# A change to a kernel

A Trainium2 kernel in raw Bass. Each change is traced through the code before it is run; then its result is given, and at the end why.

## The inputs

The reference program's inputs, by name, type and shape:

~~~text
x: float32 [2048, 512]
src: int32 [67584]
dst: int32 [67584]
edge_attr_16: float32 [67584, 16]
edge_weight: float32 [67584]
L0_gnn_Wq: float32 [512, 512]
L0_gnn_bq: float32 [512]
L0_gnn_Wk: float32 [512, 512]
L0_gnn_bk: float32 [512]
L0_gnn_Wv: float32 [512, 512]
L0_gnn_bv: float32 [512]
L0_gnn_Wo: float32 [512, 512]
L0_gnn_bo: float32 [512]
L0_gnn_We: float32 [16, 8]
L0_gnn_be: float32 [8]
L1_gnn_W1: float32 [512, 512]
L1_gnn_b1: float32 [512]
L1_gnn_W2: float32 [512, 512]
L1_gnn_b2: float32 [512]
L1_gnn_W3: float32 [512, 512]
L1_gnn_b3: float32 [512]
L2_gnn_W: float32 [512, 512]
L2_gnn_b: float32 [512]
L3_gnn_weight: float32 [512, 512]
~~~

## The kernel

This version passes the check below. Parts that the changes do not touch are left out, as marked.

~~~python
from contextlib import ExitStack
import numpy as np
import concourse.bass as bass
from concourse import mybir
from concourse.alu_op_type import AluOpType as ALU
F32, F32R, BF16, F16 = mybir.dt.float32, mybir.dt.float32r, mybir.dt.bfloat16, mybir.dt.float16
I32, U32 = mybir.dt.int32, mybir.dt.uint32
ACT = mybir.ActivationFunctionType
AX = mybir.AxisListType
P = 128
N = 2048
D = 512
E = 67584
ED = 16
H = 8
HD = D // H
GN = 64
NT = N // P
KT = D // P
NGRAPH = N // GN
PARTS = 3
WHALF = P // 2
HGRAPH = NGRAPH // 2
NUNIT = N // 2
GTILES = NUNIT // P
CPT = GN // GTILES
BATCH = HGRAPH
NBATCH = P // BATCH
EPP = E // P
FIELDS = 3 + H
# ... lines 31 to 37 left out
    def of(self, instruction, by=1):
        instruction.then_inc(self.sem, by)
        self.value += by
        return self, self.value
def wait(engine, *marks):
    for mark in marks:
        if mark is None:
            continue
        if isinstance(mark, list):
            wait(engine, *mark)
            continue
        signals, value = mark
        if signals.seen.get(id(engine), 0) < value:
            engine.wait_ge(signals.sem, value)
            signals.seen[id(engine)] = value
def make_constants(nc, keep):
    pool = nc.gpsimd
    made = Signals(nc, "constants")
    a = made.of(pool.memset(keep["ident"][:], 0.0))
    wait(pool, a)
    a = made.of(pool.affine_select(out=keep["ident"][:], in_=keep["ident"][:], compare_op=ALU.not_equal, fill=1.0, base=0,
                                   pattern=[[-1, P]], channel_multiplier=1))
    exact = {"allow_small_or_imprecise_dtypes": True}
    for half in range(2):
        rows = slice(half * WHALF, (half + 1) * WHALF)
        wait(pool, a)
        a = made.of(pool.iota(keep["d0"][rows], pattern=[[1, CPT], [GN, HGRAPH]], base=half * HGRAPH * GN, channel_multiplier=0, **exact))
        wait(pool, a)
        a = made.of(pool.iota(keep["iota_cnt"][rows], pattern=[[1, CCOLS], [0, BATCH]], base=-half * NT, channel_multiplier=0, **exact))
    wait(pool, a)
    keep["constants"] = made.of(pool.iota(keep["iota_rep"][:], pattern=[[1, P], [0, BATCH]], base=0, channel_multiplier=0, **exact))
def scales_from_moments(nc, by_dve, by_act, moments, rstd, shift):
    dve, act = nc.vector, nc.scalar
    wait(dve, (by_dve, by_dve.value))
    mark = by_dve.of(dve.tensor_scalar(rstd[:], moments[:, :, 1], LN_EPS, None, ALU.add))
    wait(act, mark)
    mark = by_act.of(act.sqrt(rstd[:], rstd[:]))
    wait(dve, mark)
    mark = by_dve.of(dve.reciprocal(rstd[:], rstd[:]))
    wait(dve, mark)
    return by_dve.of(dve.scalar_tensor_tensor(shift[:], moments[:, :, 0], -1.0, rstd[:], ALU.mult, ALU.mult))
def edge_prep(nc, io, keep):
    pe, dve, act, pool, sp = nc.tensor, nc.vector, nc.scalar, nc.gpsimd, nc.sync
    by_pe, by_dve, by_act, by_pool = (Signals(nc, f"prep_{x}") for x in ("pe", "dve", "act", "pool"))
    with ExitStack() as mem:
        sb = lambda *a: mem.enter_context(nc.sbuf_tensor(*a))
        ps = lambda *a: mem.enter_context(nc.psum_tensor(*a))
        attr = sb("attr", [P, EPP * ED], F32)
        rec = sb("rec", [P, EPP, FIELDS], F32)
        src_i = sb("src_i", [P, EPP], I32)
        dst_i = sb("dst_i", [P, EPP], I32)
        dst_next = sb("dst_next", [P, EPP], I32)
        step_f = sb("step_f", [P, EPP], F32)
        graph_i = sb("graph_i", [P, EPP], I32)
        class_i = sb("class_i", [P, EPP], I32)
        graph_key = sb("graph_key", [P, EPP], BF16)
        class_key = sb("class_key", [P, EPP], BF16)
        ew = sb("ew", [P, EPP], F32)
# ... lines 96 to 98 left out
        iota_hist = sb("iota_hist", [P, GN, 66], BF16)
        graph_hot = sb("graph_hot", [P, 2, NGRAPH, 66], BF16)
        class_hot = sb("class_hot", [P, 2, GN, 66], BF16)
        pad = sb("pad", [1, WHALF * FIELDS], F32)
        small = sb("small", [P, 1024], F32)
        small_i = sb("small_i", [P, 160], I32)
        x_part = sb("x_part", [P, 2, 4, D], F32)
        stats = sb("stats0", [P, 8 * NT], F32)
        turn_ps = ps("turn_ps", [P, 2, 512], F32)
        eb_ps = ps("eb_ps", [P, 2, 512], F32)
        hist_ps = ps("hist_ps", [P, 512], F32)
        misc_ps = ps("misc_ps", [P, 512], F32)
        in_src, in_dst, in_attr, in_w, in_we = (Signals(nc, f"in_{x}") for x in ("src", "dst", "attr", "w", "we"))
        got_dst = in_dst.of(sp.dma_start(dst_i[:], io["dst"].rearrange("(p j) -> p j", p=P)), 16)
        last = P - 1
# ... lines 114 to 120 left out
        got_we = in_we.of(sp.dma_start(be_row[:], io["L0_gnn_be"].unsqueeze(0).to_broadcast([P, H])), 16)
        got_attr = in_attr.of(act.dma_start(attr[:], io["edge_attr_16"].rearrange("(p j) f -> p (j f)", p=P)), 16)
# ... lines 123 to 125 left out
        in_next.of(sp.dma_start(dst_next[0:last, :], io["dst"][1:1 + last * EPP].rearrange("(p j) -> p j", p=last)), 16)
        got_next = in_next.of(sp.dma_start(dst_next[last:P, 0:EPP - 1], io["dst"][1 + last * EPP:E].unsqueeze(0)), 16)
        x_view = io["x"].rearrange("(t p) d -> p t d", p=P)
        in_x = [Signals(nc, f"in_x_stats{i}") for i in range(2)]
# ... lines 130 to 137 stand in the diff
        turned_free, eb_free, attr_t_free = [None, None], [None, None], [None, None]
        turned = {}
        rec_view = io["rec_dram"][0:E, :].rearrange("(p j) f -> p j f", p=P)
        def turn_attr(i0):
            s = i0 // per % 2
# ... lines 143 to 149 stand in the diff
            wait(act, t, attr_t_free[s])
            cols = slice(0, len(blocks) * P)
            turned_free[s] = turned[i0] = by_act.of(act.copy(attr_t[:, s, cols], turn_ps[:, s, cols]))
        def edge_bias(i0):
            n = min(8, nblk8 - i0)
            e = (i0 // 8) % 2
            if i0 == 0:
                turn_attr(0)
            wait(pe, got_we, eb_free[e])
            for j0 in range(i0, i0 + n, per):
# ... lines 160 to 162 left out
                for i in range(j0, min(j0 + per, nblk8)):
                    mm = pe.matmul(eb_ps[:, e, (i - i0) * 64:(i - i0 + 1) * 64], attr_t[:, s, (i - j0) * P:(i - j0 + 1) * P],
                                   we_diag[:].rearrange("p h e -> p (h e)"), start=True, stop=True)
                attr_t_free[s] = by_pe.of(mm)
            wait(dve, attr_t_free[s], got_we)
            eb = eb_ps[:, e, 0:n * 64].rearrange("p (b h e) -> p b e h", h=H, e=8)
            out = rec[:, i0 * 8:(i0 + n) * 8, 3:3 + H].rearrange("p (b e) h -> p b e h", e=8)
            eb_free[e] = by_dve.of(dve.tensor_tensor(out, eb, be_row[:].unsqueeze(1).unsqueeze(1).to_broadcast([P, n, 8, H]), ALU.add))
# ... lines 171 to 176 stand in the diff
        wait(dve, p_i)
# ... lines 178 to 192 stand in the diff
            used[c % 2] = by_pe.of(mm)
            if c == 2:
                wait(pool, got_src, got_w, got_dst)
                by_pool.of(pool.tensor_copy(rec[:, :, 0], src_i[:]))
# ... lines 197 to 202 left out
        def norm_part():
            i = parts_seen[0]
            parts_seen[0] += 1
            wait(dve, x_got[i])
            for t in range(4 * i, 4 * i + 4):
                mark = by_dve.of(dve.bn_stats(stats[:, 6 * t:6 * t + 6], x_part[:, i % 2, t % 4]))
            if i + 2 < NT // 4:
                wait(sp, mark)
                x_got.append(in_x[i % 2].of(sp.dma_start(x_part[:, i % 2], x_view[:, 4 * i + 8:4 * i + 12, :]), 16))
            wait(dve, mark)
            for t in range(4 * i, 4 * i + 4):
                by_dve.of(dve.bn_aggr(moments[:, t, :], stats[:, 6 * t:6 * t + 6]))
        def norm_scales():
            while parts_seen[0] < NT // 4:
                norm_part()
            scales_from_moments(nc, by_dve, by_act, moments, keep["rstd"], keep["shift"])
        cnt, ones, base, end, first = (small[0:NGRAPH, i * GN:(i + 1) * GN] for i in range(5))
        low = small[:, 6 * GN:6 * GN + NGRAPH]
# ... lines 221 to 227 stand in the diff
        a = by_dve.of(dve.tensor_reduce(row[0:NGRAPH], cnt, axis=AX.X, op=ALU.add))
        wait(pool, b)
        lowered = by_pool.of(pool.affine_select(out=low[0:NGRAPH], in_=low[0:NGRAPH], compare_op=ALU.is_gt, fill=0.0, base=0,
                                                pattern=[[1, NGRAPH]], channel_multiplier=-1))
        wait(pe, a, lowered)
        c0 = by_pe.of(pe.matmul(misc_ps[0:NGRAPH, 0:1], low[0:NGRAPH], row[0:NGRAPH], start=True, stop=True))
        wait(dve, c0)
        a = by_dve.of(dve.tensor_copy(base[:, 0:1], misc_ps[0:NGRAPH, 0:1]))
        wait(dve, a)
        a = by_dve.of(dve.tensor_tensor_scan(end, ones, cnt, base[:, 0:1], ALU.mult, ALU.add))
        wait(dve, a)
        a = by_dve.of(dve.tensor_tensor(first, end, cnt, ALU.subtract))
        wait(dve, a)
        a = by_dve.of(dve.tensor_scalar(span_i, cnt, float(WHALF - 1), None, ALU.add))
# ... lines 242 to 246 left out
        a = by_dve.of(dve.tensor_reduce(span_max[0:NGRAPH], span_i, axis=AX.X, op=ALU.max))
# ... lines 248 to 257 left out
        b = by_dve.of(dve.tensor_scalar(rounds, span_all, 1.0, -float(E // WHALF), ALU.max, ALU.add))
        wait(dve, a, b)
        a = by_dve.of(dve.tensor_tensor(rounds, rounds, flag, ALU.mult))
# ... lines 261 to 266 stand in the diff
        graph_of = small[0:NGRAPH, 11 * GN:11 * GN + 2 * P].rearrange("p (z n) -> p z n", z=2)
        m0 = by_pool.of(pool.memset(mask, 1.0))
        wait(pool, m0)
        m0 = by_pool.of(pool.affine_select(out=mask, in_=mask, compare_op=ALU.is_ge, fill=0.0, base=0,
                                           pattern=[[0, GTILES], [-HGRAPH, CPT]], channel_multiplier=1))
# ... lines 272 to 277 stand in the diff
        wait(pe, a, b)
        for z in range(2):
            mm = pe.matmul(misc_ps[:, 8 + z * GN:8 + (z + 1) * GN], graph_of[:, z], first, start=True, stop=True)
        spread = by_pe.of(mm)
        wait(dve, spread, masked)
        for z in range(2):
            a = by_dve.of(dve.tensor_tensor(chosen, misc_ps[:, 8 + z * GN:8 + (z + 1) * GN], mask, ALU.mult))
            wait(dve, a)
            a = by_dve.of(dve.tensor_reduce(start_at[:, :, z:z + 1], chosen.rearrange("p (t c) -> p t c", t=GTILES), axis=AX.X, op=ALU.add))
# ... lines 287 to 297 stand in the diff
def build_matrices(nc, io, keep):
    pool = nc.gpsimd
    with ExitStack() as mem:
        sb = lambda *a: mem.enter_context(nc.sbuf_tensor(*a))
        ps = lambda *a: mem.enter_context(nc.psum_tensor(*a))
        place = keep["x"][:].rearrange("p t d -> p (t d)").bitcast(BF16)
        n_src = 2 * P * BATCH
        room = {
            "gathered": sb("gathered", [P, 2, WHALF * FIELDS], F32),
# ... lines 307 to 320 left out
            "turn_ps": ps("turn2_ps", [P, 2, 512], F32),
# ... lines 322 to 326 left out
        first = {n: Signals(nc, f"first_{n}") for n in names}
# ... lines 328 to 330 left out
        build_round(nc, io, keep, room, first, True)
# ... lines 332 to 341 left out
def build_round(nc, io, keep, room, signals, first):
    pe, dve, act, pool, sp = nc.tensor, nc.vector, nc.scalar, nc.gpsimd, nc.sync
    ident, count, bias, starts = keep["ident"], keep["count"], keep["bias"], keep["starts"]
    by_pe, by_dve, by_act, by_pool = (signals[x] for x in ("pe", "dve", "act", "pool"))
# ... lines 346 to 349 left out
    w_slab, w_old, w_new, turn_ps, cnt_ps, w_ps, bias_ps = (
        room[x] for x in ("w_slab", "w_old", "w_new", "turn_ps", "cnt_ps", "w_ps", "bias_ps"))
    dlocal = fields[:, 1, :]
    a = by_dve.of(dve.tensor_scalar(idx_f[:], starts[:], float(E), float(FIELDS), ALU.min, ALU.mult))
    wait(dve, a)
    indexed = by_dve.of(dve.tensor_copy(idx[:], idx_f[:]))
    by_dve.of(dve.tensor_scalar(starts[:], starts[:], float(WHALF), None, ALU.add))
    records = io["rec_dram"].rearrange("e f -> (e f)").unsqueeze(1)
    gather_read = [None]
    turned_free = [None, None]
# ... lines 360 to 369 left out
    def prep_fields(t):
        nonlocal evacuated
        wait(pe, got[0])
        view = gathered[:].rearrange("p z (e f) -> p f (z e)", f=FIELDS)
        for f0 in range(0, FIELDS, 4):
            n = min(4, FIELDS - f0)
            bank = (f0 // 4) % 2
            wait(pe, turned_free[bank])
# ... lines 378 to 411 left out
    def hots(n):
        t, i = divmod(n, NBATCH)
        s, ts = n % 2, t % 2
        cols = slice(i * BATCH, (i + 1) * BATCH)
# ... lines 416 to 473 left out
    def weight_chunk(m):
        q, c = divmod(m, 4)
        bank = m % 2
        wait(pe, slab_done[q % 2], turned_free[bank])
# ... lines 478 to 480 left out
        if first:
            wait(act, slab_free[q % 2], new_free[bank])
            turned_free[bank] = by_act.of(act.copy(w_new[:, bank], turn_ps[:, bank]))
        else:
            wait(dve, slab_free[q % 2], old_got[bank], new_free[bank])
            old_free[bank] = turned_free[bank] = by_dve.of(dve.tensor_tensor(w_new[:, bank], turn_ps[:, bank], w_old[:, bank], ALU.add))
        load_old(m + 2)
        wait(sp, turned_free[bank])
# ... lines 489 to 499 left out
    hots(0)
    last = GTILES * NBATCH - 1
    for n in range(last + 1):
        t, i = divmod(n, NBATCH)
        if n < last:
            hots(n + 1)
# ... lines 506 to 529 left out
def attention(nc, io, keep):
    pe, dve, act, pool, sp = nc.tensor, nc.vector, nc.scalar, nc.gpsimd, nc.sync
    ident, x, rstd, shift = keep["ident"], keep["x"], keep["rstd"], keep["shift"]
    bias = keep["bias"][:].rearrange("p (h t) m -> p h t m", h=H)
    by_pe, by_dve, by_act, by_pool = (Signals(nc, f"att_{n}") for n in ("pe", "dve", "act", "pool"))
    with ExitStack() as mem:
        sb = lambda *a: mem.enter_context(nc.sbuf_tensor(*a))
        ps = lambda *a: mem.enter_context(nc.psum_tensor(*a))
        wq = keep["wq"]
        wk, wv, wo = (sb(f"w{n}_sb", [P, KT, D], F32) for n in "kvo")
        bq_col, bk_col, bv_row, bo_row, got_b = (keep[n] for n in ("bq_col", "bk_col", "bv_row", "bo_row", "got_b"))
        h = sb("h0", [P, 2, D], F32)
# ... lines 542 to 544 left out
        v = sb("v", [P, 2, 2, D], F32)
        prob = sb("prob", [P, 2, D + GN], F32)
        prob_t = sb("prob_t", [P, 2, D], F32)
# ... lines 548 to 552 left out
        s_ps = ps("s_ps", [P, 2, 2, H // 2 * GN], F32)
        pt_ps = ps("pt_ps", [P, 2, 512], F32)
        av_ps = ps("av_ps", [P, 2, 512], F32)
        SLABS = NT // 2
        x_view = io["x"].rearrange("(t p) d -> p t d", p=P)
        x_got = {}
        def load_x(slab):
            x_got[slab] = Signals(nc, f"in_x{slab}").of(sp.dma_start(x[:, 2 * slab:2 * slab + 2, :], x_view[:, 2 * slab:2 * slab + 2, :]), 16)
# ... lines 561 to 565 left out
        wait(sp, in_w["v"])
        for slab in range(2, SLABS):
            load_x(slab)
        scale = float(HD) ** -0.5
# ... lines 570 to 595 stand in the diff
        def project(slab):
            nonlocal h_t_free, proj_n
            z = slab % 2
            for j in range(2):
                t = 2 * slab + j
                wait(act, x_got[slab], h_free[j])
                relued = by_act.of(act.activation(h[:, j], x[:, t, :], ACT.Relu, bias=shift[:, t:t + 1], scale=rstd[:, t:t + 1]))
                wait(pool, relued, got_b)
                x_plus[t] = by_pool.of(pool.tensor_tensor(x[:, t, :], x[:, t, :], bo_row[:], ALU.add))
                wait(pe, relued, pt_free[j])
                for k in range(KT):
                    mm = pe.transpose(pt_ps[:, j, k * P:(k + 1) * P], h[:, j, k * P:(k + 1) * P], ident[:])
                h_free[j] = by_pe.of(mm)
                wait(act, h_free[j], h_t_free)
                pt_free[j] = turned = by_act.of(act.copy(h_t[:, :, j * P:(j + 1) * P], pt_ps[:, j].rearrange("p (k n) -> p k n", k=KT)))
# ... lines 611 to 613 left out
            for w, n in ((wq, "q"), (wk, "k")):
                for m in range(KT):
# ... lines 616 to 620 left out
                    a = by_pe.of(mm)
                    if n == "q":
                        wait(act, a, qk_free)
                        proj_free[s] = by_act.of(act.activation(q_t[:, m, :], proj_ps[:, s, 0:2 * P], ACT.Identity,
                                                                bias=bq_col[:, m:m + 1], scale=scale))
                    else:
                        wait(dve, a, qk_free)
                        proj_free[s] = by_dve.of(dve.tensor_scalar(k_t[:, m, :], proj_ps[:, s, 0:2 * P], bk_col[:, m:m + 1], None, ALU.add))
                    if m == KT - 1:
                        done.append(proj_free[s])
                    yield
            for j in range(2):
# ... lines 633 to 637 left out
                h_t_free = by_pe.of(mm)
                wait(dve, h_t_free, v_free[z])
                proj_free[s] = by_dve.of(dve.tensor_tensor(v[:, z, j, :], proj_ps[:, s], bv_row[:], ALU.add))
                if j == 1:
                    done.append(proj_free[s])
                yield
            slab_done[z] = done
        def scores(slab, j):
            nonlocal qk_free, s_free
            t = 2 * slab + j
            wait(pe, *slab_done[slab % 2], s_free)
            for g in range(2):
                nodes = slice(j * P + g * GN, j * P + (g + 1) * GN)
                for hd in range(H):
                    rows = slice(hd % 2 * HD, (hd % 2 + 1) * HD)
                    mm = pe.matmul(s_ps[g * GN:(g + 1) * GN, hd % 2, j, hd // 2 * GN:(hd // 2 + 1) * GN], q_t[rows, hd // 2, nodes],
                                   k_t[rows, hd // 2, nodes], start=True, stop=True)
            qk_free = by_pe.of(mm)
            p3 = prob[:, j, 0:D].rearrange("p (h m) -> p h m", h=H)
            wide = [P, H, GN]
            wait(dve, qk_free, prob_free[j])
            for odd in range(2):
                a = s_free = by_dve.of(dve.tensor_tensor(
                    p3.rearrange("p (h o) m -> p o h m", o=2)[:, odd], s_ps[:, odd, j].rearrange("p (h m) -> p h m", m=GN),
                    bias.rearrange("p (h o) t m -> p o h t m", o=2)[:, odd, :, t], ALU.add))
# ... lines 663 to 665 left out
            a = by_dve.of(dve.tensor_tensor(p3, p3, row_max[:, j].unsqueeze(2).to_broadcast(wide), ALU.subtract))
            wait(act, a)
            a = by_act.of(act.activation(prob[:, j, 0:D], prob[:, j, 0:D], ACT.Exp))
            wait(dve, a)
            a = by_dve.of(dve.tensor_reduce(row_sum[:, j], p3, axis=AX.X, op=ALU.add))
            wait(dve, a)
            a = by_dve.of(dve.reciprocal(row_sum[:, j], row_sum[:, j]))
            wait(dve, a)
            a = by_dve.of(dve.tensor_tensor(p3, p3, row_sum[:, j].unsqueeze(2).to_broadcast(wide), ALU.mult))
            wait(dve, a)
            prob_done[j] = by_dve.of(dve.tensor_copy(prob[:, j, D:D + GN], prob[:, j, 0:GN]))
        def mix(slab, j):
            nonlocal prob_t_free, att_t_free, proj_n
            t, z = 2 * slab + j, slab % 2
            for odd in range(2):
                wait(pe, prob_done[j], pt_free[odd])
                for i in range(KT):
                    c = i * P + odd * GN
                    mm = pe.transpose(pt_ps[:, odd, i * P:(i + 1) * P], prob[:, j, c:c + P], ident[:])
                a = prob_free[j] = by_pe.of(mm)
                wait(act, a, prob_t_free)
                pt_free[odd] = by_act.of(act.copy(prob_t[:, odd], pt_ps[:, odd]))
                yield
            wait(pe, *pt_free, *av_free)
            for g in range(2):
                rows = slice(g * GN, (g + 1) * GN)
                for hd in range(H):
# ... lines 693 to 696 left out
                    mm = pe.matmul(av_ps[hd % 2 * HD:(hd % 2 + 1) * HD, g, hd // 2 * GN:(hd // 2 + 1) * GN],
                                   v[rows, z, j, hd * HD:(hd + 1) * HD],
                                   prob_t[rows, odd, block * P + g * GN:block * P + (g + 1) * GN], start=True, stop=True)
                prob_t_free = v_free[z] = by_pe.of(mm)
                wait(act, prob_t_free, att_t_free)
                av_free[g] = by_act.of(act.copy(att_t[:, :, g * GN:(g + 1) * GN], av_ps[:, g, 0:KT * GN].rearrange("p (k n) -> p k n", k=KT)))
# ... lines 703 to 705 left out
            wait(pe, *av_free, proj_free[s], in_w["o"])
            for k in range(KT):
                mm = pe.matmul(proj_ps[:, s], att_t[:, k, :], wo[:, k, :], start=k == 0, stop=k == KT - 1)
            att_t_free = by_pe.of(mm)
            wait(dve, att_t_free, x_plus[t])
            proj_free[s] = by_dve.of(dve.tensor_tensor(x[:, t, :], x[:, t, :], proj_ps[:, s], ALU.add))
# ... lines 712 to 714 left out
            by_dve.of(dve.bn_aggr(moments[:, t, :], stats[:, 6 * t:6 * t + 6]))
            wait(sp, proj_free[s])
            stored[0] = out_x.of(sp.dma_start(io["x_dram"][t * P:(t + 1) * P, :], x[:, t, :]), 16)
            yield
# ... lines 719 to 724 stand in the diff
            scores(slab, 0)
            next(ending, None)
            next(following, None)
            scores(slab, 1)
            for _ in range(5):
                next(following, None)
            for _ in mix(slab, 0):
                next(following, None)
            ending = mix(slab, 1)
            for _ in range(3):
# ... lines 735 to 737 left out
        scales_from_moments(nc, by_dve, by_act, moments, rstd, shift)
        wait(sp, stored[0])
        nc.all_engine_barrier()
def graph_layers(nc, io, keep):
    pe, dve, act, pool, sp = nc.tensor, nc.vector, nc.scalar, nc.gpsimd, nc.sync
    ident, count = keep["ident"], keep["count"]
    by_pe, by_dve, by_act, by_pool = (Signals(nc, f"gcn_{n}") for n in ("pe", "dve", "act", "pool"))
    GROUPS, PER = 4, NT // 4
    COLS = PER * P
    with ExitStack() as mem:
        sb = lambda *a: mem.enter_context(nc.sbuf_tensor(*a))
        ps = lambda *a: mem.enter_context(nc.psum_tensor(*a))
        g = sb("g", [P, NT, 2, D], F32R)
        h_t = sb("h_gcn_t", [P, KT, N], F32)
# ... lines 752 to 758 stand in the diff
        stats = sb("stats2", [P, 8 * PER], F32)
        rstd, shift = sb("rstd1", [P, PER], F32), sb("shift1", [P, PER], F32)
        banks = ps("banks", [P, 8, 512], F32)
        turn_ps, prod_ps, agg_ps = banks[:, 0:2], banks[:, 2:4], banks[:, 4:8]
        chunk = split[:, 0].rearrange("p (r c) -> p r c", r=4)
        h_parts = split[:, 0].rearrange("p (r z k n) -> p r z k n", r=2, z=2, k=KT)
        w_parts = split[:, 1:3].rearrange("p z (k d) -> p z k d", k=KT)
        x_view = io["x_dram"].rearrange("(t p) d -> p t d", p=P)
        in_w, in_b = Signals(nc, "in_gcn_w"), Signals(nc, "in_gcn_b")
        in_x, out_x = ([Signals(nc, f"{n}_x1_{i}") for i in range(PER)] for n in ("in", "out"))
# ... lines 769 to 775 stand in the diff
            for b in range(PER):
                wait(sp, *tile_free[b])
            return in_w.of(sp.dma_start(tiles[:], weight_view(io[name])), 16)
        def split_weights(k, got, place=tiles):
            wait(act, got, w_free)
            a = by_act.of(act.copy(w_parts[:, 0, k], place[:, k]))
# ... lines 782 to 785 left out
        def split_turned_weights(o, got):
            bank = o % 2
            wait(pe, got, turn_free[bank])
            for i in range(KT):
                mm = pe.transpose(turn_ps[:, bank, i * P:(i + 1) * P], tiles[:, o, i * P:(i + 1) * P], ident[:])
            turned = by_pe.of(mm)
            source = turn_ps[:, bank].rearrange("p (i o) -> p i o", i=KT)
            hi, lo = (w_parts[:, z, :, o * P:(o + 1) * P] for z in range(2))
            wait(act, turned, w_free)
            a = by_act.of(act.copy(hi, source))
            wait(dve, a)
            turn_free[bank] = by_dve.of(dve.tensor_tensor(lo, source, hi.bitcast(F32), ALU.subtract))
            tile_free[o] = [turned]
            return turn_free[bank]
        def load_x(t, b):
            wait(sp, stored[t], *tile_free[b])
            x_got[b] = in_x[b].of(sp.dma_start(tiles[:, b], x_view[:, t, :]), 16)
        def norm_scales(first, ready):
            slots = slice(first, first + len(ready))
            moments = stats[:, 6 * PER:].rearrange("p (t two) -> p t two", two=2)
            for b, mark in zip(range(first, PER), ready):
                wait(dve, mark)
                a = by_dve.of(dve.bn_stats(stats[:, 6 * b:6 * b + 6], tiles[:, b]))
# ... lines 809 to 811 left out
            wait(dve, a, scales_free)
            a = by_dve.of(dve.tensor_scalar(rstd[:, slots], moments[:, slots, 1], LN_EPS, None, ALU.add))
            wait(act, a)
            a = by_act.of(act.sqrt(rstd[:, slots], rstd[:, slots]))
            wait(dve, a)
            a = by_dve.of(dve.reciprocal(rstd[:, slots], rstd[:, slots]))
            wait(dve, a)
            return by_dve.of(dve.scalar_tensor_tensor(shift[:, slots], moments[:, slots, 0], -1.0, rstd[:, slots], ALU.mult, ALU.mult))
        def relu_tile(b, normed, rstd_col=None, shift_col=None):
# ... lines 821 to 838 stand in the diff
                    out = h_t[:, k].rearrange("p (v b) -> p v b", b=NGRAPH)[:, :, 2 * t:2 * t + 2]
                    a = by_act.of(act.copy(out, source[:, k].rearrange("p (b v) -> p v b", b=2)))
            else:
                a = by_act.of(act.copy(h_t[:, :, t * P:(t + 1) * P], source))
            turn_free[bank] = a
            return a
        split_n = 0
        def split_h(t, h_ready):
            nonlocal split_n, h_t_free
# ... lines 848 to 851 left out
            wait(act, h_ready, chunk_free[2 * s], chunk_free[2 * s + 1])
            a = by_act.of(act.copy(hi, source))
            wait(dve, a)
            h_t_free = by_dve.of(dve.tensor_tensor(lo, source, hi.bitcast(F32), ALU.subtract))
            return s, h_t_free
        def product(t, h_split, w_ready, scale, bias_row):
            nonlocal w_free
# ... lines 859 to 864 left out
            done = by_pe.of(mm)
            w_free = chunk_free[2 * s] = chunk_free[2 * s + 1] = done
            result = prod_ps[:, s]
            if bias_row is not None:
                wait(dve, done)
                done = by_dve.of(dve.tensor_tensor(result, result, bias_row, ALU.add))
            wait(act, done, g_free)
            hi, lo = g[:, t, 0], g[:, t, 1]
            if scale is None:
                a = by_act.of(act.copy(hi, result))
                wait(dve, a)
                b = by_dve.of(dve.tensor_tensor(lo, result, hi.bitcast(F32), ALU.subtract))
            else:
                a = by_act.of(act.activation(hi, result, ACT.Copy, scale=scale[:, t:t + 1]))
                wait(dve, a)
                b = by_dve.of(dve.scalar_tensor_tensor(lo, result, scale[:, t:t + 1], hi.bitcast(F32), ALU.mult, ALU.subtract))
            prod_free[s] = b
            return b
        def products(h_ready, w_ready, scale, bias_row, before=lambda t: None):
            ready, ahead = [], None
            for t in range(NT + 1):
                if t < NT:
                    before(t)
                    following = split_h(t, h_ready[t])
                if t > 0:
                    ready.append(product(t - 1, ahead, w_ready, scale, bias_row))
# ... lines 891 to 893 left out
        def sums(g_ready, turned, finish, aside):
            nonlocal g_free
            steps = [(c, i) for c in range(GROUPS) for i in range(NT)]
            copied = {}
            def copy_chunk(n):
                if n < len(steps):
                    c, i = steps[n]
                    wait(dve, chunk_free[n % 4])
                    copied[n] = chunk_read[i] = by_dve.of(dve.tensor_copy(chunk[:, n % 4], count[:, i, c * COLS:(c + 1) * COLS]))
            for n in range(3):
                copy_chunk(n)
            for n, (c, i) in enumerate(steps):
                copy_chunk(n + 3)
                wait(pe, copied[n], g_ready[i])
                done = []
                for b in range(4):
# ... lines 910 to 915 left out
                    if i == NT - 1 or b == 3:
                        done.append(by_pe.of(mm))
                chunk_free[n % 4] = g_free = done[-1]
# ... lines 919 to 924 left out
        w_place = h_t[:, :, N - D:N]
        got = in_w.of(sp.dma_start(w_place, weight_view(io["L1_gnn_W1"])), 16)
        for b in range(2, PER):
            load_x(b, b)
        w_ready = [split_weights(k, got, w_place) for k in range(KT)]
        h_t_free = w_ready[-1]
        for b in range(PER):
            tile_free[b] = []
        with nc.allow_non_contiguous_dma(reason="a bias by partitions"):
# ... lines 934 to 951 stand in the diff
                mm = pe.matmul(agg_ps[:, c, b * P:(b + 1) * P], dis1[:, t:t + 1].to_broadcast([P, P]), ident[:], start=True, stop=True)
            a = by_pe.of(mm)
# ... lines 954 to 963 stand in the diff
            nonlocal dis2_done
            a = by_dve.of(dve.tensor_reduce(dis2[:, i:i + 1], count[:, i], axis=AX.X, op=ALU.add))
            if i == NT - 1:
                wait(act, a)
                a = by_act.of(act.sqrt(dis2[:], dis2[:]))
                wait(dve, a)
                dis2_done = by_dve.of(dve.reciprocal(dis2[:], dis2[:]))
        dis2_done = None
        def next_weights(split_one, after):
            w_ready.clear()
            aside = {(0, 1 + k): [lambda k=k: w_ready.append(split_one(k, staged[0]))] for k in range(KT)}
            aside[0, 5] = [after]
            return aside
        for layer in range(2):
            marks = [None] * GROUPS
            def to_h_t(c, done):
                cols = slice(c * COLS, (c + 1) * COLS)
                for k in range(KT):
                    wait(dve, done[k], h_t_free, dis_row_set)
                    wait(act, got_b)
                    agg_free[k] = by_dve.of(dve.tensor_tensor(h_t[:, k, cols], agg_ps[:, k], dis_row[:, cols], ALU.mult))
                    wait(act, agg_free[k])
                    marks[c] = by_act.of(act.activation(h_t[:, k, cols], h_t[:, k, cols], ACT.Relu, bias=b_col[:, layer, k:k + 1]))
            def stage():
                staged[0] = load_weights("L1_gnn_W3" if layer == 0 else "L2_gnn_W")
            aside = next_weights(split_weights, stage)
            if layer == 0:
                for i in range(NT):
                    aside[1 + i // 6, 1 + i % 6 * 2] = [lambda i=i: sum_out(i)]
            sums(g_ready, True, to_h_t, aside)
# ... lines 994 to 1000 stand in the diff
                    t = c * PER + b
                    mark = finish_tile(t, b, done[b])
                    ready.append(mark)
                    wait(sp, mark)
                    stored[t] = out_x[b].of(sp.dma_start(x_view[:, t, :], tiles[:, b]), 16)
# ... lines 1006 to 1014 stand in the diff
            aside = next_weights(split_one, lambda: load_group(0))
            for c in range(1, GROUPS):
                for b in range(PER):
                    aside[c, 3 + 2 * b] = [lambda b=b: relu(b)]
                    aside[c, 4 + 2 * b] = [lambda c=c, b=b: turn(c - 1, b)]
# ... lines 1020 to 1042 stand in the diff
            wait(act, done)
            a = by_act.of(act.activation(agg_ps[:, b], agg_ps[:, b], ACT.Relu, scale=dis2[:, t:t + 1]))
# ... lines 1045 to 1051 stand in the diff
        raw_got, raw_free = {}, {i: chunk_read[i] for i in range(NT)}
        def load_raw(n):
            half, q = divmod(n, NT)
            wait(sp, raw_free[q])
            raw_got[n] = in_raw[q].of(sp.dma_start(raw[:, q], io["weight_dram"][q, :, half * HALF:(half + 1) * HALF]), 16)
# ... lines 1057 to 1065 stand in the diff
        wait(sp, h_t_free, *stored)
        x_all_got = in_x_all.of(sp.dma_start(x_all, x_view), 16)
        part = split[:].rearrange("p s (z c) -> p s z c", z=2)
        part_free = [[chunk_free[0], chunk_free[2], w_free]] * 3
        part_ready = {}
        def split_raw(n):
# ... lines 1072 to 1075 left out
            a = by_act.of(act.copy(part[:, s, 0], raw[:, q]))
# ... lines 1077 to 1084 left out
        outs = [Signals(nc, f"out_y{i}") for i in range(PER)]
        y_free = [tile_free[b] for b in range(PER)]
        out_view = io["out"].rearrange("(t p) d -> p t d", p=P)
        for n in range(2 * NT):
            half, q = divmod(n, NT)
            split_raw(n + 2)
            wait(pe, part_ready[n], g_ready[q])
            for b in range(8):
# ... lines 1093 to 1097 left out
                if q == NT - 1 or b == 7:
                    done = by_pe.of(mm)
                if q == NT - 1:
                    t = half * 8 + b
                    slot = t % PER
                    wait(dve, done, x_all_got, *y_free[slot])
                    acc_free[b] = by_dve.of(dve.scalar_tensor_tensor(tiles[:, slot], banks[:, b], 0.0, x_all[:, t], ALU.max, ALU.add))
                    wait(sp, acc_free[b])
                    y_free[slot] = [outs[slot].of(sp.dma_start(out_view[:, t, :], tiles[:, slot]), 16)]
            part_free[n % 3] = [done]
        for slot in range(PER):
# ... lines 1109 to 1112 left out
def program(nc, io):
    io = dict(io)
    io["rec_dram"] = nc.dram_tensor("rec_dram", [E + WHALF, FIELDS], F32, kind="Internal").ap()
    io["weight_dram"] = nc.dram_tensor("weight_dram", [NT, P, N], F32, kind="Internal").ap()
    io["x_dram"] = nc.dram_tensor("x_dram", [N, D], F32, kind="Internal").ap()
    with ExitStack() as mem:
        sb = lambda *a: mem.enter_context(nc.sbuf_tensor(*a))
        keep = {
            "ident": sb("ident", [P, P], F32),
            "starts": sb("starts", [P, GTILES * 2], F32),
            "rounds": sb("rounds", [P, 1], I32),
# ... lines 1124 to 1130 stand in the diff
            build = lambda *a: edges.enter_context(nc.sbuf_tensor(*a))
# ... lines 1132 to 1138 stand in the diff
            keep["wq"] = build("wq_sb", [P, KT, D], F32)
            keep["got_wq"] = Signals(nc, "in_wq").of(nc.sync.dma_start(keep["wq"][:], weight_view(io["L0_gnn_Wq"])), 16)
            keep["bq_col"], keep["bk_col"] = build("bq_col", [P, KT], F32), build("bk_col", [P, KT], F32)
            keep["bv_row"], keep["bo_row"] = build("bv_row", [P, D], F32), build("bo_row", [P, D], F32)
            in_b = Signals(nc, "in_b")
            with nc.allow_non_contiguous_dma(reason="a bias by partitions"):
                for n in "qk":
                    in_b.of(nc.sync.dma_start(keep[f"b{n}_col"][:], column_view(io[f"L0_gnn_b{n}"])), 16)
            for n in "vo":
                keep["got_b"] = in_b.of(nc.sync.dma_start(keep[f"b{n}_row"][:], io[f"L0_gnn_b{n}"].unsqueeze(0).to_broadcast([P, D])), 16)
# ... lines 1149 to 1151 left out
def kernel(**inputs):
# ... lines 1153 to 1155 left out
    arrays, io = {}, {}
    for name in INPUTS:
        a = np.ascontiguousarray(inputs[name])
        arrays[f"in_{name}"] = a
        io[name] = nc.dram_tensor(f"in_{name}", a.shape, mybir.dt.from_np(a.dtype), kind="ExternalInput").ap()
    io["out"] = nc.dram_tensor("out_x", [N, D], F32, kind="ExternalOutput").ap()
# ... lines 1162 to 1164 left out
~~~

## The check

Each version is built for the chip and then run in the instruction-level simulator with its race detector on. The run must end, and the outputs must be finite and agree with the reference within bounds. A version can fail by a data race, a semaphore race, a deadlock, NaN or inf, wrong values, a read of memory that it has not written, or a refusal by the build. The simulator fills memory that was never written with NaN and refuses most reads of bytes that still belong to an earlier tile. The race detector takes semaphore waits and drains, with what follows from them, as order. Queue order serves between TensorE's matmuls and transposes, except in the row-tile case below; on another engine it does not order a compute instruction's write after an earlier compute instruction's read, whatever the distance. It also counts as data races, when nothing orders them, two engines on one PSUM bank and 32-partition quadrant, reads included; two matmuls from different row tiles of one tiling mode into one bank and quadrant; and two Pool instructions in which different Q7 cores both read or both write the same 16 partitions, the cores being counted from each operand's start partition. A wait on an engine's compute instruction covers its earlier compute instructions. Most reads of SBUF or PSUM bytes last written under another tensor's name are refused, padding included.

## Change 1, to the kernel above

~~~diff
--- before.py
+++ after.py
@@ -130,8 +130,6 @@
         wait(sp, got_attr)
         x_got = [in_x[i].of(sp.dma_start(x_part[:, i], x_view[:, 4 * i:4 * i + 4, :]), 16) for i in range(2)]
         ident = keep["ident"]
-        wait(pe, keep["constants"])
-        wait(dve, keep["constants"])
         out_rec = Signals(nc, "out_rec")
         nblk8 = EPP // 8
         per = 4
@@ -143,7 +141,7 @@
             blocks = range(i0, min(i0 + per, nblk8))
             if not blocks:
                 return
-            wait(pe, got_attr, turned_free[s])
+            wait(pe, got_attr, keep["constants"], turned_free[s])
             for i in blocks:
                 mm = pe.transpose(turn_ps[:, s, (i - i0) * P:(i - i0 + 1) * P], attr[:, i * P:(i + 1) * P], ident[:])
             t = by_pe.of(mm)
@@ -171,6 +169,7 @@
             wait(sp, eb_free[e], fields_set)
             return out_rec.of(sp.dma_start(rec_view[:, 8 * i0:8 * (i0 + n)], rec[:, 8 * i0:8 * (i0 + n)]), 16)
         made_iota = by_pool.of(pool.iota(iota_hist[:], pattern=[[1, GN], [0, 66]], base=0, channel_multiplier=0, allow_small_or_imprecise_dtypes=True))
+        make_constants(nc, keep)
         wait(dve, made_iota, got_dst)
         g_i = by_dve.of(dve.tensor_scalar(graph_i[:], dst_i[:], 6, None, ALU.logical_shift_right))
         p_i = by_dve.of(dve.tensor_scalar(class_i[:], dst_i[:], GN - 1, None, ALU.bitwise_and))
@@ -178,15 +177,19 @@
         by_dve.of(dve.tensor_copy(graph_key[:], graph_i[:]))
         keys = by_dve.of(dve.tensor_copy(class_key[:], class_i[:]))
         wait(dve, keys)
-        used = [None, None]
-        for c in range(EPP // 66):
+        used, hots = [None, None], {}
+        def hist_hots(c):
             wait(dve, used[c % 2])
             cols = slice(c * 66, (c + 1) * 66)
             by_dve.of(dve.tensor_tensor(graph_hot[:, c % 2], iota_hist[:, 0:NGRAPH],
                                         graph_key[:, cols].unsqueeze(1).to_broadcast([P, NGRAPH, 66]), ALU.is_equal))
-            hots = by_dve.of(dve.tensor_tensor(class_hot[:, c % 2], iota_hist[:],
-                                               class_key[:, cols].unsqueeze(1).to_broadcast([P, GN, 66]), ALU.is_equal))
-            wait(pe, hots)
+            hots[c] = by_dve.of(dve.tensor_tensor(class_hot[:, c % 2], iota_hist[:],
+                                                  class_key[:, cols].unsqueeze(1).to_broadcast([P, GN, 66]), ALU.is_equal))
+        hist_hots(0)
+        for c in range(EPP // 66):
+            if c + 1 < EPP // 66:
+                hist_hots(c + 1)
+            wait(pe, hots[c])
             for j in range(66):
                 mm = pe.matmul(hist_ps[0:NGRAPH, 0:GN], graph_hot[:, c % 2, :, j], class_hot[:, c % 2, :, j],
                                start=c == 0 and j == 0, stop=c == EPP // 66 - 1 and j == 65)
@@ -221,7 +224,7 @@
         row, viol, flag, rounds, span_max, viol_all, span_all = (small[:, 7 * GN + i:7 * GN + i + 1] for i in range(7))
         span_i = small_i[0:NGRAPH, 0:GN]
         wait(dve, used[(EPP // 66 - 1) % 2])
-        a = by_dve.of(dve.tensor_copy(cnt, hist_ps[0:NGRAPH, 0:GN]))
+        cnt_set = a = by_dve.of(dve.tensor_copy(cnt, hist_ps[0:NGRAPH, 0:GN]))
         by_dve.of(dve.memset(ones, 1.0))
         b = by_dve.of(dve.memset(low, 1.0))
         wait(dve, a, b)
@@ -261,6 +264,18 @@
         b = by_dve.of(dve.tensor_scalar(first, first, flag[0:NGRAPH], None, ALU.mult))
         wait(dve, a, b)
         keep["rounds_set"] = by_dve.of(dve.tensor_scalar(keep["rounds"][0:1, :], rounds[0:1], float(E // WHALF), None, ALU.add))
+        wait(pe, b, cnt_set, keep["constants"])
+        for z in range(2):
+            mm = pe.matmul(misc_ps[z * GN:(z + 1) * GN, 256:256 + NT], cnt, ident[0:NGRAPH, 0:NGRAPH].rearrange("g (t z) -> g z t", z=2)[:, z],
+                           start=True, stop=True)
+        a = by_pe.of(mm)
+        dis1 = keep["dis1"]
+        wait(dve, a)
+        a = by_dve.of(dve.tensor_scalar(dis1[:], misc_ps[:, 256:256 + NT], 1.0, 1.0, ALU.add, ALU.max))
+        wait(act, a)
+        a = by_act.of(act.sqrt(dis1[:], dis1[:]))
+        wait(dve, a)
+        by_dve.of(dve.reciprocal(dis1[:], dis1[:]))
         mask = small[:, 8 * GN:9 * GN]
         chosen = small[:, 9 * GN:10 * GN]
         start_at = keep["starts"][:].rearrange("p (t z) -> p t z", z=2)
@@ -272,6 +287,7 @@
         wait(pool, m0)
         masked = by_pool.of(pool.affine_select(out=mask, in_=mask, compare_op=ALU.is_ge, fill=0.0, base=HGRAPH - 1,
                                                pattern=[[0, GTILES], [HGRAPH, CPT]], channel_multiplier=-1))
+        wait(dve, keep["constants"])
         for z in range(2):
             a = by_dve.of(dve.tensor_copy(graph_of[:, z].rearrange("p (c b) -> p c b", c=CPT),
                                           ident[0:NGRAPH, z * HGRAPH:(z + 1) * HGRAPH].unsqueeze(1).to_broadcast([NGRAPH, CPT, HGRAPH])))
@@ -287,11 +303,10 @@
             wait(dve, a)
         padded = by_dve.of(dve.memset(pad[:], -1.0))
         wait(sp, padded)
-        stored = out_rec.of(sp.dma_start(io["rec_dram"][E:E + WHALF, :].rearrange("e f -> (e f)").unsqueeze(0), pad[:]), 16)
+        out_rec.of(sp.dma_start(io["rec_dram"][E:E + WHALF, :].rearrange("e f -> (e f)").unsqueeze(0), pad[:]), 16)
         for i0 in range(8 * (EPP // 66 - 3), nblk8, 8):
             stored = edge_bias(i0)
-            if i0 // 8 % 2 == 0:
-                norm_part()
+            norm_part()
         norm_scales()
         wait(sp, stored)
         nc.all_engine_barrier()
@@ -570,26 +585,9 @@
         wait(dve, got_b)
         bq_scaled = by_dve.of(dve.tensor_scalar(bq_col[:], bq_col[:], scale, None, ALU.mult))
         wait(act, bq_scaled)
-        count, ones, dis1 = keep["count"], keep["ones"], keep["dis1"]
-        by_dve.of(dve.memset(ones[:], 1.0))
-        for t in range(NT):
-            diag = count[:, t, t * P:(t + 1) * P]
-            looped = by_dve.of(dve.tensor_tensor(diag, diag, ident[:], ALU.add))
-        wait(pe, looped)
-        for t in range(NT):
-            for i in range(NT):
-                mm = pe.matmul(av_ps[:, 0, t:t + 1], count[:, i, t * P:(t + 1) * P], ones[:], start=i == 0, stop=i == NT - 1)
-        a = by_pe.of(mm)
-        wait(dve, a)
-        degree_read = a = by_dve.of(dve.tensor_scalar(dis1[:], av_ps[:, 0, 0:NT], 1.0, None, ALU.max))
-        wait(act, a)
-        a = by_act.of(act.sqrt(dis1[:], dis1[:]))
-        wait(dve, a)
-        by_dve.of(dve.reciprocal(dis1[:], dis1[:]))
         h_t_free = att_t_free = prob_t_free = qk_free = s_free = None
         h_free, proj_free, prob_free, v_free = ([None, None] for _ in range(4))
-        pt_free, prob_done = [None, None], [None, None]
-        av_free = [degree_read, None]
+        pt_free, prob_done, av_free = ([None, None] for _ in range(3))
         proj_n = 0
         slab_done = [[], []]
         x_plus = {}
@@ -719,6 +717,10 @@
         out_x, stored = Signals(nc, "out_x0"), [None]
         for _ in project(0):
             pass
+        count = keep["count"]
+        for t in range(NT):
+            diag = count[:, t, t * P:(t + 1) * P]
+            by_dve.of(dve.tensor_tensor(diag, diag, ident[:], ALU.add))
         ending = iter(())
         for slab in range(SLABS):
             following = project(slab + 1) if slab + 1 < SLABS else iter(())
@@ -752,7 +754,7 @@
         split = sb("split", [P, 3, KT * D], F32R)
         dis_row = sb("dis_row", [P, N], F32)
         tiles = sb("tiles", [P, PER, D], F32)
-        h = sb("h_gcn", [P, D], F32)
+        h = sb("h_gcn", [P, 2, D], F32)
         dis1, dis2 = keep["dis1"], sb("dis2", [P, NT], F32)
         b_col = sb("b_col", [P, 2, KT], F32)
         b_row = sb("b_row", [P, D], F32)
@@ -769,7 +771,8 @@
         turn_free, prod_free, agg_free = [None] * 2, [None] * 2, [None] * PER
         chunk_free = [None] * 4
         tile_free = [[] for _ in range(PER)]
-        w_free = h_free = h_t_free = g_free = scales_free = None
+        h_free = [None, None]
+        w_free = h_t_free = g_free = scales_free = None
         stored = [None] * NT
         x_got = [None] * PER
         def load_weights(name):
@@ -821,18 +824,17 @@
             nonlocal scales_free
             if rstd_col is None:
                 rstd_col, shift_col = rstd[:, b:b + 1], shift[:, b:b + 1]
-            wait(act, normed, h_free)
-            a = scales_free = by_act.of(act.activation(h[:], tiles[:, b], ACT.Relu, bias=shift_col, scale=rstd_col))
+            wait(act, normed, h_free[b % 2])
+            a = scales_free = by_act.of(act.activation(h[:, b % 2], tiles[:, b], ACT.Relu, bias=shift_col, scale=rstd_col))
             tile_free[b] = tile_free[b] + [a]
             return a
         def turn_tile(t, relued, by_graph):
-            nonlocal h_free
             bank = t % 2
             wait(pe, relued, turn_free[bank])
             for k in range(KT):
-                mm = pe.transpose(turn_ps[:, bank, k * P:(k + 1) * P], h[:, k * P:(k + 1) * P], ident[:])
-            h_free = by_pe.of(mm)
-            wait(act, h_free, h_t_free)
+                mm = pe.transpose(turn_ps[:, bank, k * P:(k + 1) * P], h[:, bank, k * P:(k + 1) * P], ident[:])
+            h_free[bank] = by_pe.of(mm)
+            wait(act, h_free[bank], h_t_free)
             source = turn_ps[:, bank].rearrange("p (k n) -> p k n", k=KT)
             if by_graph:
                 for k in range(KT):
@@ -934,18 +936,20 @@
             in_b.of(sp.dma_start(b_col[:, 0, :], column_view(io["L1_gnn_b1"])), 16)
             in_b.of(sp.dma_start(b_col[:, 1, :], column_view(io["L1_gnn_b2"])), 16)
         got_b = in_b.of(sp.dma_start(b_row[:], io["L1_gnn_b3"].unsqueeze(0).to_broadcast([P, D])), 16)
-        def start_pair(pair):
+        pair_relued = {}
+        def relu_pair(pair):
             first = pair % 2 * 2
-            marks = []
             for b in range(first, first + 2):
+                t = 2 * pair + b - first
                 tile_free[b] = []
-                t = 2 * pair + b - first
-                relued = relu_tile(b, x_got[b], keep["rstd"][:, t:t + 1], keep["shift"][:, t:t + 1])
-                marks.append(turn_tile(t, relued, False))
+                pair_relued[t] = relu_tile(b, x_got[b], keep["rstd"][:, t:t + 1], keep["shift"][:, t:t + 1])
                 if t + 4 < NT:
                     load_x(t + 4, b)
-            return marks
-        h_ready = start_pair(0)
+        def turn_pair(pair):
+            return [turn_tile(t, pair_relued[t], False) for t in (2 * pair, 2 * pair + 1)]
+        relu_pair(0)
+        h_ready = turn_pair(0)
+        relu_pair(1)
         for c in range(GROUPS):
             for b in range(PER):
                 t = c * PER + b
@@ -954,10 +958,14 @@
             wait(act, a)
             agg_free[c] = by_act.of(act.copy(dis_row[:, c * COLS:(c + 1) * COLS], agg_ps[:, c]))
         dis_row_set = agg_free[GROUPS - 1]
-        h_ready += start_pair(1)
+        h_ready += turn_pair(1)
+        relu_pair(2)
         def pair_ahead(t):
-            if t % 2 == 0 and t + 4 < NT:
-                h_ready.extend(start_pair(t // 2 + 2))
+            pair = t // 2 + 2
+            if t % 2 == 0 and pair < NT // 2:
+                h_ready.extend(turn_pair(pair))
+            if t % 2 == 1 and pair + 1 < NT // 2:
+                relu_pair(pair + 1)
         g_ready = products(h_ready, w_ready, dis1, None, pair_ahead)
         staged = [load_weights("L1_gnn_W2")]
         def sum_out(i):
@@ -994,7 +1002,7 @@
             g_ready = products([marks[t // PER] for t in range(NT)], w_ready, dis1, None)
         def sums_into_x(g_ready, split_one, finish_tile, by_graph):
             h_ready = [None] * NT
-            relued, normed = [None], [None]
+            relued, normed = {}, [None]
             def finish(c, done):
                 ready = []
                 for b in range(PER):
@@ -1006,9 +1014,9 @@
                     tile_free[b] = [stored[t]]
                 normed[0] = norm_scales(0, ready)
             def relu(b):
-                relued[0] = relu_tile(b, normed[0])
+                relued[b] = relu_tile(b, normed[0])
             def turn(c, b):
-                h_ready[c * PER + b] = turn_tile(c * PER + b, relued[0], by_graph)
+                h_ready[c * PER + b] = turn_tile(c * PER + b, relued[b], by_graph)
             def load_group(c):
                 for b in range(PER):
                     load_x(c * PER + b, b)
@@ -1020,23 +1028,22 @@
                 aside[c, 10].append(lambda c=c: load_group(c))
             sums(g_ready, False, finish, aside)
             def last(b):
-                relu(b)
                 turn(GROUPS - 1, b)
-            return h_ready, last
+            return h_ready, last, relu
         def finish_layer1(t, b, done):
             wait(pool, x_got[b], got_b)
             a = by_pool.of(pool.tensor_tensor(tiles[:, b], tiles[:, b], b_row[:], ALU.add))
             wait(dve, done, a)
             agg_free[b] = by_dve.of(dve.scalar_tensor_tensor(tiles[:, b], agg_ps[:, b], dis1[:, t:t + 1], tiles[:, b], ALU.mult, ALU.add))
             return agg_free[b]
-        h_ready, last = sums_into_x(g_ready, split_turned_weights, finish_layer1, False)
+        h_ready, last, relu_last = sums_into_x(g_ready, split_turned_weights, finish_layer1, False)
         wait(sp, agg_free[PER - 1])
         got_b = in_b.of(sp.dma_start(b_row[:], io["L2_gnn_b"].unsqueeze(0).to_broadcast([P, D])), 16)
         wait(dve, got_b)
         wait(act, dis2_done)
         def last_ahead(t):
-            if t % 2 == 1 and t // 2 < PER:
-                last(t // 2)
+            if t < 2 * PER:
+                relu_last(t // 2) if t % 2 == 0 else last(t // 2)
         g_ready = products(h_ready, w_ready, dis2, b_row[:], last_ahead)
         staged[0] = load_weights("L3_gnn_weight")
         def finish_layer2(t, b, done):
@@ -1045,7 +1052,7 @@
             wait(dve, a, x_got[b])
             agg_free[b] = by_dve.of(dve.tensor_tensor(tiles[:, b], tiles[:, b], agg_ps[:, b], ALU.add))
             return agg_free[b]
-        h_ready, last = sums_into_x(g_ready, split_weights, finish_layer2, True)
+        h_ready, last, relu_last = sums_into_x(g_ready, split_weights, finish_layer2, True)
         HALF = N // 2
         raw = count[:].rearrange("p t n -> p (t n)").bitcast(F32).rearrange("p (r c) -> p r c", c=HALF)
         in_raw = [Signals(nc, f"in_raw{i}") for i in range(NT)]
@@ -1057,9 +1064,12 @@
         wait(sp, g_free)
         for n in range(NT):
             load_raw(n)
+        relu_last(0)
         for b in range(PER):
+            if b + 1 < PER:
+                relu_last(b + 1)
             last(b)
-        wait(act, h_free)
+        wait(act, *h_free)
         g_ready = products([h_ready[-1]] * NT, w_ready, None, None)
         x_all = h_t[:].rearrange("p k n -> p (k n)").rearrange("p (t d) -> p t d", d=D)
         in_x_all = Signals(nc, "in_x_all")
@@ -1124,7 +1134,6 @@
             "rstd": sb("rstd0", [P, NT], F32),
             "shift": sb("shift0", [P, NT], F32),
             "dis1": sb("dis1", [P, NT], F32),
-            "ones": sb("ones", [P, 1], F16),
         }
         keep["count"] = sb("count", [P, NT, N], F16)
         with ExitStack() as edges:
@@ -1132,7 +1141,6 @@
             keep["d0"] = build("d0", [P, P], F32)
             keep["iota_rep"] = build("iota_rep", [P, P, BATCH], BF16)
             keep["iota_cnt"] = build("iota_cnt", [P, CCOLS, BATCH], BF16)
-            make_constants(nc, keep)
             edge_prep(nc, io, keep)
             keep["bias"] = build("bias", [P, H * NT, GN], F32)
             keep["x"] = build("x_sb", [P, NT, D], F32)
~~~

### Trace

1. Hunks in order:
- edge_prep: the early PE and DVE waits on `keep["constants"]` go; turn_attr gains one for PE.
- `make_constants` now runs after the iota_hist iota, so Pool writes ident, d0, iota_cnt and iota_rep there.
- Histogram: `hist_hots(c)` fills graph_hot/class_hot slot c%2 one chunk ahead.
- `cnt_set` is named. Two matmuls go into misc_ps columns 256:272, then dis1 is computed. DVE waits for constants before graph_of.
- norm_part runs on every trip of the tail loop.
- attention: the degree block goes, and the diagonal adds move after `project(0)`.
- graph_layers: h becomes [P,2,D], h_free becomes two marks, and relu is split from turn.
- program: `ones` goes, and make_constants moves.

2. Does anything read ident before it is made? The first PE reader is the transpose in turn_attr, behind `wait(pe, got_attr, keep["constants"], ...)`. edge_bias is first called after make_constants has set the key. DVE reads ident in the graph_of copies, behind the new wait. Any DVE read in the unprinted lines after an edge_bias would follow PE marks that PE gave after its constants wait. d0, iota_rep and iota_cnt are read in build_round, past the barrier that ends edge_prep.

3. Pool neighbours. iota_hist covers 128 partitions and is followed without a wait by `memset(keep["ident"])`, also 128 partitions from 0, so each core keeps its own partitions. The half iotas starting at partition 64 each stand behind `wait(pool, a)` and are followed by one. The final iota_rep is again 128 partitions from 0, like the rec copies after it. The Trainium skill says Pool cores are unordered between instructions, but nothing here reads a neighbour core's partitions without a wait.

4. Histogram, EPP = 528, 8 chunks. hist_hots(0) has used[0] None. c=0: hist_hots(1), used[1] None; PE waits hots[0] and sets used[0]. c=1: hist_hots(2) waits used[0] of c=0. c=4: hist_hots(5) waits used[1] of c=3. c=7: no further call; used[1] is set, and `used[(EPP // 66 - 1) % 2]` is used[1]. PE waits the class_hot mark, which covers the graph_hot write issued before it. No wait names a later instruction.

5. dis1 matmul shapes. lhsT cnt is [32,64]. rhs is ident[0:32,0:32] viewed g z t at z, giving [32,16] with step 2. Output is partitions 64z to 64z+63, 16 fp32 columns, in one bank. K starts at row 0 and columns start at 0 or 64, so both share row tile 0. The value at (64z+v, t) is cnt[2t+z, v], the edge count for dst (2t+z)*64+v = 128t+64z+v. That is node p of tile t.

6. Is this the old degree? The old one summed column t*P+p of count over all row tiles, after ident was added to the diagonal. In sums the columns of count are aggregation targets (`dis_row[:, cols]` scales them), so the column is dst. cnt counts every dst, sorted or not. Add 1, then max 1, matches the diagonal plus max 1. Whether lines 242–257 rewrite cnt is not printed; the printed scan, subtract and span code reads it as counts.

7. misc_ps ordering. PE waits b, the DVE multiply on first, so every earlier DVE read of that bank is complete. DVE reads columns 256:272 after `wait(dve, a)`. The next PE write, `graph_of[:, z]`, waits the later graph_of copy on DVE, which covers the dis1 read. start=True clears bits, but no group is open there. All 128 partitions are written. The sqrt and reciprocal stand behind `wait(act, a)` and `wait(dve, a)`, on engines with legal operands. dis1 is next read past barriers.

8. norm_part count. Tail i0 = 40, 48, 56, 64: four calls. Might an earlier loop also call it, making x_got[4] an index error? Its `def` follows the histogram loop, so the loop could not call it. parts_seen reaches 4 and norm_scales calls none. x_got gains [2] at i=0 and [3] at i=1, each after `wait(sp, mark)`. The dropped `stored` name was overwritten anyway; out_rec still counts the pad DMA, and the last edge_bias mark includes it.

9. Attention. Removed with the block: PE on looped and ACT/DVE waits around dis1. None guarded q, k or v work: ACT keeps `wait(act, bq_scaled)`, and DVE keeps got_b. av_free [None, None] is right because av_ps has no reader before mix. The diagonal adds touch disjoint count blocks, read next in graph_layers after `nc.all_engine_barrier()`. ident and count start on the same partition.

10. Space in graph_layers, bytes per partition: g 65536, count 65536, h_t 32768, split 24576, dis_row 8192, tiles 8192, h 4096, b_row 2048, ident 512, stats 128, b_col 32, dis2 64, starts 64, rounds 4, rstd0/shift0/dis1 192, rstd1/shift1 32. The sum is 211972. The limit by the Trainium skill's SBUF size table is about 208 KiB, leaving about 900. Rounding the few small tensors to 32 bytes costs 60 more. It fits unless the builder reserves about a kilobyte beyond this.

11. h slot parity. relu_tile writes h[:, b % 2]; turn_tile reads h[:, t % 2]. In relu_pair t = 2*pair + b - first with first 0 or 2, so parities agree; in sums_into_x t = 4c+b agrees too.

12. Pair schedule. relu 0, turn 0, relu 1, turn 1, relu 2. Then t=0 turn 2; t=1 relu 3; t=2 turn 3; t=9 relu 7; t=10 turn 7; t=11 stops at 8 < 8. Each relu pair is issued after the previous pair's turn, so `wait(act, normed, h_free[b % 2])` names the right transposes. h_ready holds tiles 0 to 5 before split_h(0) and 8, 9 before split_h(4). Loads: relu_pair(1) issues tiles 6 and 7 into slots 2 and 3, and relu_pair(3) waits them. `load_x` waits tile_free[b], which holds the relu that last read the slot.

13. Could SP and ACT wait on each other? SP waits relus already issued; ACT waits loads issued one pair-cycle earlier. The chain only points backwards.

14. Layer tails. last_ahead: t=0 relu 0, t=1 turn 12, up to t=6 relu 3, t=7 turn 15, before split_h(12). Relu 2 at t=4 waits h_free[0] from t=1. The third-layer tail is relu 0, relu 1, turn 12, relu 2 (waits turn 12), turn 13, relu 3 (waits turn 13), turn 14, turn 15. `wait(act, *h_free)` covers both slots. scales_free is the last ACT relu, which covers earlier ones before rstd is rewritten.

15. No fault is found. The riskiest new access is the misc_ps[.., 256:272] write feeding dis1, closed by `wait(pe, b, cnt_set, keep["constants"])` and the DVE wait after it. The tightest fact is the roughly 1 KB left in SBUF. The forecast is a pass.

Verdict before the run: it passes the check (chance of passing: 87 in 100).

### Result

The version passed the check.

## Why change 1 passed

A near version failed with a data race:

~~~text
PsumBankConflict: PSUM bank conflict (core 0): DVE READ(misc_ps) and the earlier PE WRITE(misc_ps) both use PSUM bank 5, partitions 0-31, and nothing orders them: the earlier instruction is PE instruction #614 and engine DVE is only synchronized with PE instructions through #613.
Prior Instruction I-840 :  PE Matmult out=[dt.float32@misc_ps_set+256:[[512, 64], [1, 16]]] in=[dt.float32@ident_set:[[128, 32], [2, 16]], dt.float32@small_set:[[1024, 32], [1, 64]]] start_tensor_calc=True stop_tensor_calc=True tile_size=(32, 64) tile_position=(0, 0) 
[cut]
~~~

From that version to this one:

~~~diff
--- before.py
+++ after.py
@@ -265,5 +265,5 @@
         wait(dve, a, b)
         keep["rounds_set"] = by_dve.of(dve.tensor_scalar(keep["rounds"][0:1, :], rounds[0:1], float(E // WHALF), None, ALU.add))
-        wait(pe, cnt_set, keep["constants"])
+        wait(pe, b, cnt_set, keep["constants"])
         for z in range(2):
             mm = pe.matmul(misc_ps[z * GN:(z + 1) * GN, 256:256 + NT], cnt, ident[0:NGRAPH, 0:NGRAPH].rearrange("g (t z) -> g z t", z=2)[:, z],
~~~

The added degree matmuls write columns 256 and up of `misc_ps`, in the bank that DVE still reads for `base[:, 0:1]`. `cnt_set` marks the copy of `hist_ps` into `cnt`, issued before that read. `b` marks the later `tensor_scalar(first, first, flag[0:NGRAPH], ...)`, and a wait on an engine's compute instruction covers its earlier compute instructions. So `wait(pe, b, cnt_set, keep["constants"])` holds the matmuls until the earlier DVE reads of the bank are done. `wait(dve, a)` then orders the degree read after them.

The near version differs only by lacking `b`. Its message names Matmult I-840, output at `misc_ps` plus 256, as PE instruction #614. DVE was synchronized only through #613, yet read bank 5, partitions 0-31. The matmul's data inputs were ready once `cnt` and `ident` existed, so PE could run ahead. The message as printed does not show the reading instruction; it is the copy of `misc_ps[0:NGRAPH, 0:1]` into `base[:, 0:1]`, behind `wait(dve, c0)`.

The deciding rule is stated by the check and the message: two engines on one bank and 32-partition quadrant need an order, even at different columns. The Trainium skill's PSUM page says the same of the chip and reports `PSUM_COLLISION` with wrong data. That the near version would collide there is not run.

The trace in hindsight. The forecast was right. Step 7 decided it: it names "the DVE multiply on first" as the mark that completes the earlier DVE reads of the bank, which is the wait the near version lacks. Recounts agree: 528 records per partition and 8 histogram chunks, tail values 40, 48, 56 and 64 for four `norm_part` calls, and 211972 bytes against about 208 KiB, leaving about 900. Step 6 rested on unprinted lines for `cnt` staying unchanged, and step 10 on the builder reserving less than about a kilobyte more; the pass settles both for this build and this check. Step 2 left possible DVE reads of `ident` in unprinted lines open; no refusal came. None of this shows anything about a chip.

To carry over. When a change adds a matmul into unused columns of a PSUM bank already in use, check that PE waits for the other engine's last earlier read of that bank and quadrant, not only for the matmul's own inputs.
